# A change to a kernel

A Trainium2 kernel in raw Bass. Each change is traced through the code before it is run; then its result is given, and at the end why.

## The inputs

From the reference program:

~~~python
kernel_name = 'mk_xattn_ffn_d1_seqx_r8_694b48'
~~~

The reference program's inputs, by name, type and shape:

~~~text
x: float32 [8, 256, 128]
ctx_2048: float32 [8, 512, 256]
L0_xattn_w_qkv: float32 [384, 128]
L0_xattn_w_proj: float32 [128, 128]
L0_xattn_b_proj: float32 [128]
L0_ffn_conf_w: float32 [8, 128]
L0_ffn_conf_b: float32 [8]
L0_ffn_gate_w: float32 [8, 512, 128]
L0_ffn_up_w: float32 [8, 512, 128]
L0_ffn_down_w: float32 [8, 128, 512]
L0_ffn_wealth: float32 [8]
~~~

## The kernel

This version passes the check below. Parts that the changes do not touch are left out, as marked.

~~~python
from contextlib import ExitStack
import numpy as np
import concourse.bass as bass
from concourse import mybir
F32 = mybir.dt.float32
F32R = mybir.dt.float32r
I32 = mybir.dt.int32
ALU = mybir.AluOpType
ACT = mybir.ActivationFunctionType
AX = mybir.AxisListType
P = 128
B, N, C = 8, 256, 128
NC_ = 512
HEADS, D = 16, 8
QT = N // P
CT = NC_ // P
KT = CT + QT
KEYS = KT * P
TILES = B * QT
G = 4
T = HEADS // G
QUADS = B * T
ROWS = 32
SCALE = float(D) ** -0.5
EPS = 1e-5
E, I = 8, 512
IC = I // P
BANK = 512
def wait_for(engine, sem, value):
    if not isinstance(value, int) or value > 0:
        engine.wait_ge(sem, value)
def layernorm(vec, act, src, dst, stats, aggr, rstd, done):
    stats_in, aggr_in, std_in, rstd_in, norm_out = done
    def vector_stats():
        for i in range(TILES):
            vec.bn_stats(stats[:, i, :], src[:, i, :])\
               .then_inc(stats_in, 1)
        for i in range(TILES):
            vec.wait_ge(stats_in, i + 1)
            vec.bn_aggr(aggr[:, i, :], stats[:, i, :]).then_inc(aggr_in, 1)
    def scalar_std(eps):
        act.wait_ge(aggr_in, TILES)
        act.activation(rstd[:, 0, :], aggr[:, :, 1], ACT.Sqrt, bias=eps, scale=1.0).then_inc(std_in, 1)
    def vector_norm(i, first=False):
        if first:
            vec.wait_ge(std_in, 1)
            vec.reciprocal(rstd[:, 1, :], rstd[:, 0, :]).then_inc(rstd_in, 1)
            vec.wait_ge(rstd_in, 1)
        vec.tensor_scalar(dst[:, i, :], src[:, i, :], aggr[:, i, 0:1], rstd[:, 1, i:i + 1],
                          ALU.subtract, ALU.mult).then_inc(norm_out, 1)
    return vector_stats, scalar_std, vector_norm
XUNITS = 2 * KT
MUNITS = G + G // 2
GROUPS = 6
OWN = NC_
RING = 3
PAIR = G // 2
TILE = P // 2
STEP = 4
MAX_ROW = 3
def attend(nc, m, d):
    with ExitStack() as ctx:
        sem = lambda name: ctx.enter_context(nc.semaphore(name))
        sb = lambda name, shape, dt=F32: ctx.enter_context(nc.sbuf_tensor(name, shape, dt))
        psum = lambda name, banks=1: ctx.enter_context(nc.psum_tensor(name, [P, banks * BANK], F32))
        x_in, w_in, bias_in, proj_in = [sem(f"x_in{i}") for i in range(2)], sem("w_in"), sem("bias_in"), sem("proj_in")
        keysT_in, values_in = [sem(f"keysT_in{i}") for i in range(2)], [sem(f"values_in{i}") for i in range(2)]
        ident_zero, ident_done, const_done = sem("ident_zero"), sem("ident_done"), sem("const_done")
        blocks_zero, rows_const, mask_ready = sem("blocks_zero"), sem("rows_const"), sem("mask_ready")
        values_const, maxes_const = sem("values_const"), sem("maxes_const")
        stats_in, aggr_in, std_in, rstd_in, norm_out = [sem(n) for n in ("ln1_stats", "ln1_aggr", "ln1_std", "ln1_rstd", "ln1_norm")]
        xt_filled, xt_copied = sem("xt_filled"), sem("xt_copied")
        kq_filled, kq_copied = sem("kq_filled"), sem("kq_copied")
        v_filled, v_copied = sem("v_filled"), sem("v_copied")
        ctx_split, own_split, own_first = sem("ctx_split"), sem("own_split"), sem("own_first")
        bias_added = sem("bias_added")
        rows_in, max_in = [sem(f"rows_in{t}") for t in range(T)], [sem(f"max_in{t}") for t in range(T)]
        values_ready = sem("values_ready")
        max_filled, max_done, rowmax_ready, split_max = sem("max_filled"), sem("max_done"), sem("rowmax_ready"), sem("split_max")
        maxT_filled, maxT_copied = sem("maxT_filled"), sem("maxT_copied")
        exp_filled, exp_done = sem("exp_filled"), sem("exp_done")
        pv_filled, pv_copied = sem("pv_filled"), sem("pv_copied")
        out_filled, rsum_ready, out_done = sem("out_filled"), sem("rsum_ready"), sem("out_done")
        attnT_filled, attnT_copied = sem("attnT_filled"), sem("attnT_copied")
        proj_filled, proj_done = sem("proj_filled"), sem("proj_done")
        stats, aggr = sb("ln1_stats_sb", [P, TILES, 6]), sb("ln1_aggr_sb", [P, TILES, 2])
        warm = sb("warm", [P, 2])
        rstd = sb("ln1_rstd_sb", [P, 2, TILES])
        xn, xnT = sb("xn", [P, TILES, C]), sb("xnT", [P, N])
        wqkv, wproj, bias = sb("wqkv", [P, 3 * C]), sb("wproj", [P, C]), sb("bias", [P, C])
        ident_r = sb("ident_r", [P, P], F32R)
        raw = sb("raw", [P, 2, NC_ + 2 * N])
        parts = sb("parts", [P, 2, 2, NC_ + 2 * N], F32R)
        keys = sb("keys", [P, T, KEYS], F32R)
        masked = sb("masked", [P, 2, 2, PAIR, N])
        head_hot, mask = sb("head_hot", [P, HEADS]), sb("mask", [P, PAIR])
        blocks = sb("blocks", [P, T, PAIR, N], F32R)
        ctx_v, own_v = sb("ctx_v_sb", [P, 2, CT, C]), sb("own_v", [P, 2, QT, C])
        value_cols = sb("value_cols", [P, T, KT, G, ROWS])
        max_part, rowmax = sb("max_part", [P, 2, 2, 2, PAIR, QT]), sb("rowmax", [P, 2, G, QT])
        maxes, maxT = sb("maxes", [P, 2, QT, P], F32R), sb("maxT", [2 * G, 2, N], F32R)
        probs = [sb(f"probs{i}", [P, KT, G, N]) for i in range(2)]
        pv_sb, rsum = sb("pv_sb", [P, N]), sb("rsum", [P, 2, QT, G, 1])
        attn, attnT = sb("attn", [P, QT, C]), sb("attnT", [P, QT, P])
        max_ps = [psum(f"max_ps{i}", 2) for i in range(2)]
        ring_ps = [psum(f"ring_ps{i}") for i in range(RING)]
        pv_ps = psum("pv_ps")
        parts_f, keys_f, blocks_f, maxT_f = [a[:].bitcast(F32) for a in (parts, keys, blocks, maxT)]
        FIRST = 2 * QT
        block = ctx.enter_context(nc.Block())
        def steps(step):
            for s in range(-2, QUADS + 2):
                step(s, *divmod(s, T))
        has_scores = lambda s: 0 <= s < QUADS
        turns = [("xT", 0), ("kq", 0), ("v", 0), ("xT", 1)]
        for s in range(-2, QUADS + 2):
            b, r = divmod(s, T)
            later = 0 <= b < B - 2
            turns += [("exp", s * XUNITS + u) for u in range(2) if has_scores(s)]
            turns += [("proj", b - 1)] if r == 1 and b >= 1 else [("kq", b + 2)] if r == 2 and b + 2 < B else []
            turns += [("exp", s * XUNITS + u) for u in range(2, 4) if has_scores(s)]
            turns += [("max", s + 1)] if has_scores(s + 1) else []
            turns += [("exp", s * XUNITS + u) for u in range(4, 8) if has_scores(s)]
            turns += [("out", s - 1)] if 1 <= s <= QUADS else []
            turns += [("exp", s * XUNITS + u) for u in range(8, XUNITS) if has_scores(s)]
            turns += [("attnT", b - 1)] if r == 0 and b >= 1 else [("xT", b + 2)] if r == 1 and later else \
                [("v", b + 2)] if r == 2 and b + 2 < B else []
        turn = {unit: n for n, unit in enumerate(turns)}
        taken = {"exp": (exp_done, 1), "max": (maxT_copied, 1), "out": (out_done, 1), "attnT": (attnT_copied, 1),
                 "proj": (proj_done, 1), "xT": (xt_copied, 1), "kq": (kq_copied, 2), "v": (v_copied, 1)}
        def bank(kind, index):
            return ring_ps[turn[kind, index] % RING]
        def free_bank(pe, kind, index):
            n = turn[kind, index]
            if n >= RING:
                before, count = turns[n - RING]
                sem, parts_each = taken[before]
                pe.wait_ge(sem, parts_each * (count + 1))
            return ring_ps[n % RING]
        def load_keysT(engine, c):
            engine.dma_start(raw[:, c % 2, 0:NC_], d["ctx_kT"][c]).then_inc(keysT_in[c % 2], 16)
        def spread_blocks(engine, q):
            c, t = divmod(q, T)
            for j, part in enumerate((0, 0, 1)):
                engine.dma_start(blocks_f[j::STEP, t], masked[ROWS * t:ROWS * (t + 1), c % 2, part])\
                      .then_inc(rows_in[t], 16)
        def mask_queries(engine, c, part):
            spread = [P, PAIR, N]
            return engine.tensor_tensor(masked[:, c % 2, part],
                                        parts_f[:, c % 2, part, KEYS:KEYS + N].unsqueeze(1).to_broadcast(spread),
                                        mask[:].unsqueeze(2).to_broadcast(spread), ALU.mult)
        rows_spread = lambda q: 16 * (6 + 7 * (q // T))
        @block.sync
        def _(sp):
            def load_values(c):
                sp.dma_start(ctx_v[:, c % 2], d["ctx_v"][c].rearrange("(t p) f -> p t f", p=P)).then_inc(values_in[c % 2], 16)
            def spread_rows(q):
                c, t = divmod(q, T)
                high, rest = parts_f[:, c % 2, 0], parts_f[:, c % 2, 1]
                head = slice(ROWS * t, ROWS * (t + 1))
                for j, part in enumerate((high, rest, high)):
                    sp.dma_start(keys_f[j::STEP, t, :], part[head, 0:KEYS]).then_inc(rows_in[t], 16)
                if q:
                    spread_blocks(sp, q)
                if c:
                    sp.dma_start(blocks_f[MAX_ROW::ROWS, t], blocks_f[MAX_ROW + STEP::ROWS, t])\
                      .then_inc(rows_in[t], 16)
            x_view = d["x"].rearrange("b (t p) c -> p (b t) c", p=P)
# ... lines 169 to 172 left out
            load_values(0)
            sp.dma_start(bias[:], d["b_proj"].rearrange("(a c) -> a c", a=1).to_broadcast([P, C])).then_inc(bias_in, 16)
            sp.dma_start(wproj[:], d["w_projT"]).then_inc(proj_in, 16)
            load_values(1)
# ... lines 177 to 184 left out
            def step(s, b, r):
                if r == 0 and 0 <= b < B - 2:
                    sp.wait_ge(ctx_split, 2 * b + 2)
                    load_keysT(sp, b + 2)
                if r == 1 and 0 <= b < B - 2:
                    sp.wait_ge(values_ready, 2 * T * (b + 1))
                    load_values(b + 2)
                if has_scores(s + 1):
                    sp.wait_ge(maxT_copied, s + 2)
                    q = (s + 1) % T
                    sp.dma_start(blocks_f[MAX_ROW::ROWS, q], maxT_f[:, (s + 1) % 2, :]).then_inc(max_in[q], 16)
                if 4 <= s < 4 + 2 * E:
                    e, (w, src) = (s - 4) % E, ((m.gate, "gateT"), (m.up, "upT"))[(s - 4) // E]
                    sp.dma_start(w[:, e, :], d[src][e]).then_inc(m.gate_up_in, 16)
                if has_scores(s) and s + T < QUADS:
                    c = (s + T) // T
                    sp.wait_ge(ctx_split, 2 * c + 2)
                    sp.wait_ge(own_split, 4 * c)
                    sp.wait_ge(exp_filled, (s + 1) * XUNITS)
                    spread_rows(s + T)
            steps(step)
        @block.gpsimd
        def _(pool):
            heads = lambda ap: ap.rearrange("p k (g d) -> p k g d", d=D)
            def split(done, before, c, cols):
                pool.tensor_copy(parts[:, c % 2, 0, cols], raw[:, c % 2, cols]).then_inc(done, 1)
                pool.wait_ge(done, before + 1)
                pool.tensor_tensor(parts[:, c % 2, 1, cols], raw[:, c % 2, cols], parts[:, c % 2, 0, cols], ALU.subtract)\
                    .then_inc(done, 1)
            def split_context(c):
                pool.wait_ge(keysT_in[c % 2], 16 * (c // 2 + 1))
                if c >= 2:
                    for t in range(T):
                        pool.wait_ge(rows_in[t], rows_spread(T * (c - 2)))
                split(ctx_split, 2 * c, c, slice(0, NC_))
            def split_own(c):
                pool.wait_ge(kq_copied, 2 * c + 2)
                split(own_split, 4 * c - 4, c, slice(OWN, OWN + 2 * N))
                for part in range(2):
                    pool.wait_ge(own_split, 4 * c - 3 + part)
                    mask_queries(pool, c, part).then_inc(own_split, 1)
            def fill_values(q):
                c, t = divmod(q, T)
                cols = slice(G * D * t, G * D * (t + 1))
                if t == 0:
                    pool.wait_ge(values_in[c % 2], 16 * (c // 2 + 1))
                    pool.wait_ge(v_copied, c + 1)
                pool.tensor_copy(value_cols[:, t, 0:CT, :, 0:D], heads(ctx_v[:, c % 2, :, cols])).then_inc(values_ready, 1)
                pool.tensor_copy(value_cols[:, t, CT:KT, :, 0:D], heads(own_v[:, c % 2, :, cols])).then_inc(values_ready, 1)
            def add_bias(c):
                pool.wait_ge(norm_out, QT * (c + 1))
                tiles = m.x[:, QT * c:QT * (c + 1), :]
                pool.tensor_tensor(tiles, tiles, bias[:].unsqueeze(1).to_broadcast([P, QT, C]), ALU.add)\
                    .then_inc(bias_added, 1)
            pool.memset(m.eps[:], EPS).then_inc(const_done, 1)
            pool.memset(m.ident[:], 0.0).then_inc(ident_zero, 1)
            pool.wait_ge(ident_zero, 1)
            pool.affine_select(out=m.ident[:], in_=m.ident[:], compare_op=ALU.not_equal, fill=1.0, base=0,
                               pattern=[[-1, P]], channel_multiplier=1).then_inc(ident_done, 1)
            for t in range(T):
                pool.memset(blocks[:, t].bitcast(F32), 0.0).then_inc(blocks_zero, 1)
            split_context(0)
            pool.wait_ge(ident_done, 1)
            pool.tensor_copy(ident_r[:], m.ident[:]).then_inc(ident_done, 1)
            pool.memset(maxes[:].bitcast(F32), 0.0).then_inc(maxes_const, 1)
            pool.memset(m.ones[:], 1.0)
            pool.memset(value_cols[:, :, :, :, D:D + 1], 1.0).then_inc(values_const, 1)
            pool.memset(value_cols[:, :, :, :, D + 1:ROWS], 0.0).then_inc(values_const, 1)
            split_context(1)
            for q in range(3):
                fill_values(q)
            pool.wait_ge(bias_in, 16)
            pool.wait_ge(mask_ready, 2)
            def step(s, b, r):
                if has_scores(s + 1):
                    par, q = (s + 1) % 2, s + 1
                    slots = maxes[:, par, :, 0:2 * G].rearrange("p q (a h g) -> p a h g q", a=2, h=2)
                    all_max = rowmax[:, par].rearrange("p (a g) q -> p a g q", a=2)
                    pool.wait_ge(rowmax_ready, q + 1)
                    if q == 0:
                        pool.wait_ge(maxes_const, 1)
                    if q >= 2:
                        pool.wait_ge(maxT_filled, q - 1)
                    pool.tensor_copy(slots[:, :, 0], all_max).then_inc(split_max, 1)
                    pool.wait_ge(split_max, 2 * q + 1)
                    pool.tensor_tensor(slots[:, :, 1], all_max, slots[:, :, 0], ALU.subtract).then_inc(split_max, 1)
                if 0 <= s and s + 3 < QUADS:
                    wait_for(pool, pv_filled, s)
                    fill_values(s + 3)
                if r == 3 and b == -1:
                    split_own(1)
                    add_bias(0)
                    add_bias(1)
                if 0 <= b < B - 2:
                    if r == 1:
                        add_bias(b + 2)
                    if r == 2:
                        split_context(b + 2)
                    if r == 3:
                        split_own(b + 2)
            steps(step)
        @block.scalar
        def _(act):
            def deviation(first, last, done):
                act.wait_ge(aggr_in, last)
                act.activation(rstd[:, 0, first:last], aggr[:, first:last, 1], ACT.Sqrt, bias=m.eps[:], scale=1.0)\
                   .then_inc(std_in, 1)
            def copy_xT(c):
                act.wait_ge(xt_filled, c + 1)
                wait_for(act, v_filled, c)
                act.activation(xnT[:], bank("xT", c)[:, 0:N], ACT.Copy).then_inc(xt_copied, 1)
            def copy_keys_queries(c):
                act.wait_ge(kq_filled, c + 1)
                if c == 2:
                    act.wait_ge(own_first, 2)
                if c > 2:
                    act.wait_ge(own_split, 4 * (c - 2))
                act.activation(raw[:, c % 2, OWN:OWN + N], bank("kq", c)[:, 0:N], ACT.Copy).then_inc(kq_copied, 1)
                act.activation(raw[:, c % 2, OWN + N:OWN + 2 * N], bank("kq", c)[:, N:2 * N], ACT.Copy, scale=SCALE)\
                   .then_inc(kq_copied, 1)
            def copy_values(c):
                act.wait_ge(v_filled, c + 1)
                if c >= 2:
                    act.wait_ge(values_ready, 2 * T * (c - 1))
                act.activation(own_v[:, c % 2], bank("v", c)[:, 0:QT * C].rearrange("p (q c) -> p q c", c=C), ACT.Copy)\
                   .then_inc(v_copied, 1)
            load_keysT(act, 0)
# ... lines 312 to 323 left out
            def step(s, b, r):
                par = s % 2
                for u in range(XUNITS):
                    if u == 4:
                        if r == 2 and b + 2 < B:
                            copy_keys_queries(b + 2)
                        if 1 <= s <= QUADS:
                            act.wait_ge(pv_filled, s)
                            wait_for(act, out_filled, s - 1)
                            act.activation(pv_sb[:], pv_ps[:, 0:N], ACT.Copy).then_inc(pv_copied, 1)
                        if has_scores(s + 1):
                            act.wait_ge(maxT_filled, s + 2)
                            if s + 1 >= 2:
                                act.wait_ge(max_in[(s - 1) % T], 16 * ((s - 1) // T + 1))
                            act.activation(maxT[:, (s + 1) % 2, :], bank("max", s + 1)[0:2 * G, 0:N].bitcast(F32R), ACT.Copy)\
                               .then_inc(maxT_copied, 1)
                    if has_scores(s):
                        if u == 0:
                            wait_for(act, pv_filled, s - 1)
                        k, a = divmod(u, 2)
                        act.wait_ge(exp_filled, s * XUNITS + u + 1)
                        act.activation(probs[par][:, k, PAIR * a:PAIR * (a + 1)],
                                       bank("exp", s * XUNITS + u)[:].rearrange("p (g n) -> p g n", n=N), ACT.Exp).then_inc(exp_done, 1)
                if r == 0 and b >= 1:
                    act.wait_ge(attnT_filled, b)
                    wait_for(act, proj_filled, b - 1)
                    act.activation(attnT[:], bank("attnT", b - 1)[:, 0:QT * P].rearrange("p (q n) -> p q n", n=P), ACT.Copy)\
                       .then_inc(attnT_copied, 1)
                if r == 1 and 0 <= b < B - 2:
                    copy_xT(b + 2)
                if r == 2 and b + 2 < B:
                    copy_values(b + 2)
            steps(step)
        @block.vector
        def _(vec):
            def statistics(first, last):
                for i in range(first, last):
                    vec.bn_stats(stats[:, i, :], m.x[:, i, :]).then_inc(stats_in, 1)
                for i in range(first, last):
                    vec.wait_ge(stats_in, i + 1)
                    vec.bn_aggr(aggr[:, i, :], stats[:, i, :]).then_inc(aggr_in, 1)
            def inverse(first, last, count):
                vec.wait_ge(std_in, count)
                vec.reciprocal(rstd[:, 1, first:last], rstd[:, 0, first:last]).then_inc(rstd_in, 1)
                vec.wait_ge(rstd_in, count)
            def normalize_x(c):
                for i in range(QT * c, QT * (c + 1)):
                    vec.tensor_scalar(xn[:, i, :], m.x[:, i, :], aggr[:, i, 0:1], rstd[:, 1, i:i + 1],
                                      ALU.subtract, ALU.mult).then_inc(norm_out, 1)
            def reduce_unit(q, w):
                par = q % 2
                vec.wait_ge(max_filled, q * MUNITS + w + 1)
                if w < G:
                    g, i = divmod(w, QT)
                    out, bank = max_part[:, par, 0, :, g, i], max_ps[w % 2][:].rearrange("p (a n) -> p a n", n=NC_)
                else:
                    out, bank = max_part[:, par, 1, :, w - G], max_ps[w % 2][:].rearrange("p (a q n) -> p a q n", a=2, n=N)
                vec.reduce_max(out, bank, axis=AX.X).then_inc(max_done, 1)
            def row_maxima(q):
                par = q % 2
                vec.wait_ge(max_done, q * MUNITS + MUNITS)
                wait_for(vec, split_max, 2 * (q - 1))
                merged = max_part[:, par].rearrange("p k a g q -> p k (a g) q")
                vec.tensor_tensor(rowmax[:, par], merged[:, 0], merged[:, 1], ALU.max)\
                   .then_inc(rowmax_ready, 1)
            def normalize(q):
                t, par = q % T, q % 2
                quad_out = bank("out", q)[:, 0:QT * P].rearrange("p (q g k) -> p q g k", q=QT, g=G)
                vec.wait_ge(out_filled, q + 1)
                vec.reciprocal(rsum[:, par], quad_out[:, :, :, D:D + 1]).then_inc(rsum_ready, 1)
                vec.wait_ge(rsum_ready, q + 1)
                if t == 0:
                    wait_for(vec, attnT_filled, q // T)
                vec.tensor_tensor(attn[:, :, G * D * t:G * D * (t + 1)].rearrange("p q (g k) -> p q g k", g=G),
                                  quad_out[:, :, :, 0:D], rsum[:, par].to_broadcast([P, QT, G, D]), ALU.mult)\
                   .then_inc(out_done, 1)
            vec.memset(keys[:].bitcast(F32), -1.0).then_inc(rows_const, 1)
            vec.wait_ge(x_in[0], 16)
            statistics(0, FIRST)
            inverse(0, FIRST, 1)
            normalize_x(0)
            normalize_x(1)
            vec.wait_ge(x_in[1], 16)
            vec.wait_ge(ident_done, 1)
            vec.tensor_reduce(head_hot[:], m.ident[:].rearrange("p (h d) -> p h d", d=D), axis=AX.X, op=ALU.add)\
               .then_inc(mask_ready, 1)
            vec.wait_ge(mask_ready, 1)
            vec.tensor_reduce(mask[:], head_hot[:].rearrange("p (t g) -> p g t", g=PAIR), axis=AX.X, op=ALU.add)\
               .then_inc(mask_ready, 1)
            statistics(FIRST, FIRST + 4)
            vec.wait_ge(mask_ready, 2)
            own = slice(OWN, OWN + 2 * N)
            vec.wait_ge(kq_copied, 2)
            vec.tensor_copy(parts[:, 0, 0, own], raw[:, 0, own]).then_inc(own_first, 1)
            vec.wait_ge(own_first, 1)
            vec.tensor_tensor(parts[:, 0, 1, own], raw[:, 0, own], parts[:, 0, 0, own], ALU.subtract).then_inc(own_first, 1)
            for part in range(2):
                vec.wait_ge(own_first, part + 1)
                mask_queries(vec, 0, part).then_inc(own_first, 1)
            statistics(FIRST + 4, TILES)
            inverse(FIRST, TILES, 2)
            def step(s, b, r):
                for w in range(MUNITS):
                    if has_scores(s + 2):
                        reduce_unit(s + 2, w)
                    if w == 1 and r == 1 and b >= 1:
                        vec.wait_ge(proj_filled, b)
                        vec.wait_ge(bias_added, b)
                        tiles = m.x[:, QT * (b - 1):QT * b, :]
                        vec.tensor_tensor(tiles, bank("proj", b - 1)[:, 0:QT * C].rearrange("p (q c) -> p q c", c=C), tiles,
                                          ALU.add)\
                           .then_inc(proj_done, 1)
                    if w == 1 and r == 0 and 0 <= b < B - 2:
                        normalize_x(b + 2)
                    if w == 3 and 1 <= s <= QUADS:
                        normalize(s - 1)
                if has_scores(s + 2):
                    row_maxima(s + 2)
            steps(step)
        @block.tensor
        def _(pe):
            def transpose_x(c):
                pe.wait_ge(norm_out, QT * (c + 1))
                ps = free_bank(pe, "xT", c)
                for q in range(QT):
                    mm = pe.transpose(ps[:, q * P:(q + 1) * P], xn[:, QT * c + q, :], m.ident[:])
                mm.then_inc(xt_filled, 1)
            def project_keys_queries(c):
                pe.wait_ge(xt_copied, c + 1)
                ps = free_bank(pe, "kq", c)
                pe.matmul(ps[:, 0:N], wqkv[:, C:2 * C], xnT[:], start=True, stop=True)
                pe.matmul(ps[:, N:2 * N], wqkv[:, 0:C], xnT[:], start=True, stop=True).then_inc(kq_filled, 1)
            def project_values(c):
                ps = free_bank(pe, "v", c)
                for q in range(QT):
                    mm = pe.matmul(ps[:, q * C:(q + 1) * C], xnT[:, q * P:(q + 1) * P], wqkv[:, 2 * C:3 * C],
                                   start=True, stop=True)
                mm.then_inc(v_filled, 1)
            def max_half(q, w, a):
                t, rows = q % T, slice(TILE * a, TILE * (a + 1))
                if w == 0 and a:
                    pe.wait_ge(rows_in[t], rows_spread(q))
                if a:
                    wait_for(pe, max_done, q * MUNITS + w - 1)
                if w < G:
                    g, i = divmod(w, QT)
                    mm = pe.matmul(max_ps[w % 2][:, a * BANK:(a + 1) * BANK], blocks[rows, t, g, i * P:(i + 1) * P],
                                   keys[rows, t, 0:NC_], start=True, stop=True)
                else:
                    for i in range(QT):
                        first = a * BANK + i * N
                        mm = pe.matmul(max_ps[w % 2][:, first:first + N], blocks[rows, t, w - G, i * P:(i + 1) * P],
# ... lines 476 to 478 left out
            def transpose_maxima(q):
                pe.wait_ge(split_max, 2 * q + 2)
                ps = free_bank(pe, "max", q)[:].bitcast(F32R)
                for i in range(QT):
                    mm = pe.transpose(ps[:, i * P:(i + 1) * P], maxes[:, q % 2, i, :], ident_r[:])
                mm.then_inc(maxT_filled, 1)
            def exp_unit(q, u):
                t, (k, a) = q % T, divmod(u, 2)
                rows = slice(TILE * a, TILE * (a + 1))
                if u == 0:
                    pe.wait_ge(max_in[t], 16 * (q // T + 1))
                ps = free_bank(pe, "exp", q * XUNITS + u)
                pe.matmul(ps[:], keys[rows, t, k * P:(k + 1) * P], blocks[rows, t], start=True, stop=True)\
                  .then_inc(exp_filled, 1)
            def pv_tile(q, k):
                t = q % T
                if k == 0:
                    pe.wait_ge(values_ready, 2 * q + 2)
                    wait_for(pe, pv_copied, q)
                pe.wait_ge(exp_done, q * XUNITS + 2 * (k + 1))
                for g in range(G):
                    mm = pe.matmul(pv_ps[ROWS * g:ROWS * (g + 1), 0:N], value_cols[:, t, k, g, :],
                                   probs[q % 2][:, k, g, :], start=(k == 0), stop=(k == KT - 1))
                if k == KT - 1:
                    mm.then_inc(pv_filled, 1)
            def transpose_out(q):
                pe.wait_ge(pv_copied, q + 1)
                ps = free_bank(pe, "out", q)
                for i in range(QT):
                    mm = pe.transpose(ps[:, i * P:(i + 1) * P], pv_sb[:, i * P:(i + 1) * P], m.ident[:])
                mm.then_inc(out_filled, 1)
            def transpose_attention(b):
                pe.wait_ge(out_done, T * (b + 1))
                ps = free_bank(pe, "attnT", b)
                for i in range(QT):
                    mm = pe.transpose(ps[:, i * P:(i + 1) * P], attn[:, i, :], m.ident[:])
                mm.then_inc(attnT_filled, 1)
            def project_out(b):
                pe.wait_ge(attnT_copied, b + 1)
                ps = free_bank(pe, "proj", b)
                for i in range(QT):
                    mm = pe.matmul(ps[:, i * C:(i + 1) * C], attnT[:, i, :], wproj[:], start=True, stop=True)
                mm.then_inc(proj_filled, 1)
            pe.wait_ge(ident_done, 1)
# ... lines 523 to 531 left out
            def step(s, b, r):
                for i in range(GROUPS):
                    if i == 1:
                        if r == 1 and b >= 1:
                            project_out(b - 1)
                        if r == 2 and b + 2 < B:
                            project_keys_queries(b + 2)
                    if i == 2 and has_scores(s + 1):
                        transpose_maxima(s + 1)
                    for a in range(2):
                        if has_scores(s + 2):
                            max_half(s + 2, i, 1 - a)
                        if has_scores(s):
                            exp_unit(s, 2 * i + a)
                    if i == 3 and 1 <= s <= QUADS:
                        transpose_out(s - 1)
                    if i == 5:
                        if r == 0 and b >= 1:
                            transpose_attention(b - 1)
                        if r == 1 and 0 <= b < B - 2:
                            transpose_x(b + 2)
                        if r == 2 and b + 2 < B:
                            project_values(b + 2)
                    if i == 1 and has_scores(s - 1):
                        for k in (4, 5):
                            pv_tile(s - 1, k)
                    if i in (3, 5) and has_scores(s):
                        for k in (i - 3, i - 2):
                            pv_tile(s, k)
            steps(step)
class Memory:
    def __init__(self, nc, ctx):
        sb = lambda name, shape, dt=F32: ctx.enter_context(nc.sbuf_tensor(name, shape, dt))
        self.x = sb("x", [P, TILES, C])
        self.gate, self.up = sb("gate", [P, E, I]), sb("up", [P, E, I])
        self.ones = sb("ones", [P, P])
        self.eps = sb("eps_sb", [P, 1])
        self.ident = sb("ident", [P, P])
        self.gate_up_in = ctx.enter_context(nc.semaphore("gate_up_in"))
def build(nc, d, out):
    with ExitStack() as ctx:
        m = Memory(nc, ctx)
        attend(nc, m, d)
        experts(nc, m, d, out)
SLOTS = (2 * TILES * P + E * (P - 1)) // P
SLOTS_PAD = -(-SLOTS // 4) * 4
PICKS = 2 * TILES * P
VECTOR_SLOTS = 5 * TILES // 4
CHUNKS = 4
def experts(nc, m, d, out):
    with ExitStack() as ctx:
        sem = lambda name: ctx.enter_context(nc.semaphore(name))
        sb = lambda name, shape, dt=F32: ctx.enter_context(nc.sbuf_tensor(name, shape, dt))
        psum = lambda name: ctx.enter_context(nc.psum_tensor(name, [P, BANK], F32))
# ... lines 586 to 608 left out
        h_dram = nc.dram_tensor("h_rows", (TILES * P, C), F32, kind="Internal").ap()
        outs_dram = nc.dram_tensor("pick_outs", (PICKS + SLOTS_PAD * P, C), F32, kind="Internal").ap()
# ... lines 611 to 618 left out
        before = sb("before", [P, P])
# ... lines 620 to 635 left out
        pair, pair2 = sb("pair", [P, TILES, E, E]), sb("pair2", [P, TILES, E, E])
# ... lines 637 to 661 left out
        CONSTS = 8
        block = ctx.enter_context(nc.Block())
        def slots(engine, step, last):
            for j in range(8):
                step(*divmod(j, 4))
            with engine.Fori(2, SLOTS_PAD // 4 - 1) as i:
                for r in range(4):
                    step(i, r)
            for r in range(last - (SLOTS_PAD - 4)):
                step(SLOTS_PAD // 4 - 1, r)
        def exists(i, r, shift):
            return not isinstance(i, int) or 0 <= 4 * i + r + shift < SLOTS_PAD
        def hot_slot(engine, k):
            return engine.tensor_scalar(slot_hot[:, k, :], slot_of[:], slot[:, k:k + 1], pick_id[:, k:k + 1],
                                        ALU.is_equal, ALU.mult)
        @block.sync
        def _(sp):
# ... lines 679 to 696 left out
        def _(pool):
# ... lines 698 to 723 left out
            def load(r):
                pool.indirect_dma_start(x_in[:, r, :], None, h_dram,
                                        bass.IndirectOffsetOnAxis(ap=source_now[:, r:r + 1], axis=0))\
                    .then_inc(x_loaded[r], 16)
            def step(i, r):
                j = 4 * i + r
                before2, before1 = (r - 2) % 4, (r - 1) % 4
                if exists(i, r, 3):
                    pool.wait_ge(xT_filled, j + 1)
                    pool.wait_ge(source_copied, j + 4)
                if exists(i, r, -2):
                    pool.wait_ge(y_copied, j - 1)
                    pool.wait_ge(target_copied, j - 1)
                if exists(i, r, -5):
                    pool.wait_ge(y_stored[before1], (i + (r - 5) // 4 + 1) * 16)
                if exists(i, r, 4):
                    pool.tensor_copy(source_now[:, r:r + 1], source[:, bass.ds(j + 4, 1)]).then_inc(source_copied, 1)
                if exists(i, r, -1):
                    pool.tensor_copy(target_now[:, before1:before1 + 1], target[:, bass.ds(j - 1, 1)])\
                        .then_inc(target_copied, 1)
                if exists(i, r, 3):
                    load((r + 3) % 4)
                if exists(i, r, -2):
                    pool.indirect_dma_start(outs_dram,
                                            bass.IndirectOffsetOnAxis(ap=target_now[:, before2:before2 + 1], axis=0),
                                            y_out[:, before2, :], None).then_inc(y_stored[before2], 16)
            for r in range(4):
                pool.tensor_copy(source_now[:, r:r + 1], source[:, r:r + 1]).then_inc(source_copied, 1)
# ... lines 752 to 756 left out
        def _(act):
            _, scalar_std, _ = layernorm(None, act, m.x, h, stats, aggr, rstd, ln)
            scalar_std(m.eps[:])
            for k in range(4):
                act.wait_ge(ht_filled, k + 1)
                act.activation(hT[:, k * BANK:(k + 1) * BANK], t_ps[k % 2][:], ACT.Copy).then_inc(ht_copied, 1)
            act.wait_ge(logits_done, 1)
            act.activation(bids[:], z[:], ACT.Sigmoid).then_inc(conf_done, 1)
            act.wait_ge(gap_ready, 2)
            act.activation(weight[:], gap[:], ACT.Sigmoid).then_inc(weights_done, 1)
            def step(i, r):
                j = 4 * i + r
                if exists(i, r, 0):
                    act.wait_ge(gate_filled, j + 1)
                    wait_for(act, act_done, j - 1)
                    act.activation(silu[:, r % 2, :], gate_ps[r % 2][:], ACT.Silu).then_inc(silu_done, 1)
                if exists(i, r, -1):
                    act.wait_ge(actT_filled, j)
                    wait_for(act, y_filled, j - 2)
                    act.activation(hiddenT[:, (r - 1) % 2], at_ps[(r - 1) % 2][:].rearrange("p (c n) -> p c n", n=P),
                                   ACT.Copy).then_inc(actT_copied, 1)
            slots(act, step, SLOTS_PAD + 1)
            n = TILES // CHUNKS
# ... lines 780 to 785 left out
        def _(vec):
            vector_stats, _, vector_norm = layernorm(vec, None, m.x, h, stats, aggr, rstd, ln)
            vector_stats()
            for i in range(TILES):
# ... lines 790 to 793 left out
            vec.wait_ge(logits_filled, 1)
            over_tiles = lambda ap: ap.unsqueeze(1).to_broadcast([P, TILES, E])
            vec.tensor_tensor(z[:], up_ps[1][:, 0:TILES * E].rearrange("p (t e) -> p t e", e=E),
                              over_tiles(conf_all[:, 0, :]), ALU.add).then_inc(logits_done, 1)
            steps = [0]
            def then(op):
                steps[0] += 1
                op.then_inc(route, 1)
                vec.wait_ge(route, steps[0])
            vec.wait_ge(conf_done, 1)
            then(vec.tensor_tensor(bids[:], bids[:], over_tiles(conf_all[:, 1, :]), ALU.mult))
            pairs = [P, TILES, E, E]
            this, other = bids[:].unsqueeze(3).to_broadcast(pairs), bids[:].unsqueeze(2).to_broadcast(pairs)
            vec.wait_ge(mask_ready, 2)
            vec.wait_ge(const_ready, CONSTS)
            vec.tensor_tensor(pair2[:], other, this, ALU.is_gt)
            then(vec.tensor_tensor(pair[:], other, this, ALU.is_equal))
            then(vec.tensor_tensor(pair[:], pair[:], earlier[:].unsqueeze(1).to_broadcast(pairs), ALU.mult))
            then(vec.tensor_tensor(pair[:], pair[:], pair2[:], ALU.add))
            then(vec.tensor_reduce(rank[:], pair[:], axis=AX.X, op=ALU.add))
            vec.tensor_scalar(picks[:, 0:TILES, :], rank[:], 1.5, None, ALU.is_lt).then_inc(picks_ready, 1)
            for k in range(2):
                op = vec.tensor_scalar(top[:, k], rank[:], float(k), None, ALU.is_equal)
            then(op)
            for k in range(2):
                op = vec.tensor_tensor(picked[:, k], top[:, k], bids[:], ALU.mult)
            then(op)
            then(vec.tensor_reduce(best[:, :, :, 0], picked[:], axis=AX.X, op=ALU.add))
# ... lines 822 to 824 left out
            then(vec.tensor_copy(count[:], t_ps[0][:, TILES * E:(TILES + 1) * E]))
            then(vec.tensor_tensor(full[:], count[:].unsqueeze(2).to_broadcast([P, E, TILES]), tile_start[:], ALU.is_gt))
            then(vec.tensor_reduce(tiles_of[:], full[:], axis=AX.X, op=ALU.add))
            then(vec.tensor_tensor(before_e[:], earlier[:], tiles_of[:].unsqueeze(1).to_broadcast([P, E, E]), ALU.mult))
            then(vec.tensor_reduce(first[:], before_e[:], axis=AX.X, op=ALU.add))
            then(vec.scalar_tensor_tensor(place[:], over_tiles(first[:]), float(P),
                                          t_ps[0][:, 0:TILES * E].rearrange("p (t e) -> p t e", e=E),
                                          ALU.mult, ALU.add))
            for k in range(2):
                op = vec.tensor_tensor(picked[:, k], top[:, k], place[:], ALU.mult)
            then(op)
            then(vec.tensor_reduce(row_f[:], picked[:], axis=AX.X, op=ALU.add))
            then(vec.tensor_copy(row[:], row_f[:].rearrange("p k t -> p (k t)")))
            vec.tensor_scalar(lane_i[:], row[:], P - 1, None, ALU.bitwise_and)
            then(vec.tensor_scalar(slot_i[:], row[:], P.bit_length() - 1, None, ALU.logical_shift_right))
            vec.tensor_copy(slot[:], slot_i[:]).then_inc(lanes_ready, 1)
            vec.tensor_copy(lane[:], lane_i[:]).then_inc(lanes_ready, 1)
            vec.wait_ge(lanes_ready, 2)
            for k in range(2 * TILES):
                vec.tensor_scalar(lane_hot[:, k, :], lane_index[:], lane[:, k:k + 1], None, ALU.is_equal)\
                   .then_inc(one_lane, 1)
                if k < VECTOR_SLOTS:
                    hot_slot(vec, k).then_inc(one_slot, 1)
            then(vec.tensor_tensor(end[:], first[:], tiles_of[:], ALU.add))
            then(vec.tensor_tensor(ended[:], slot_index[:], end[0:1].unsqueeze(1).to_broadcast([1, SLOTS_PAD, E]), ALU.is_ge))
            then(vec.tensor_reduce(slot_e[:], ended[:, :, 0:E - 1], axis=AX.X, op=ALU.add))
            vec.tensor_copy(table[:], slot_e[:]).then_inc(table_ready, 1)
            vec.wait_ge(picks_found, 1)
            then(vec.tensor_copy(found[:], gate_ps[0][:, 0:SLOTS_PAD]))
            vec.scalar_tensor_tensor(spare[:], found[:], 0.0, spare_id[:], ALU.is_equal, ALU.mult)
            then(vec.tensor_scalar(second[:], found[:], float(TILES * P) + 0.5, float(TILES * P), ALU.is_gt, ALU.mult))
            vec.scalar_tensor_tensor(target[:], spare[:], -1.0, found[:], ALU.add, ALU.add).then_inc(sources_ready, 1)
            then(vec.tensor_tensor(token[:], found[:], second[:], ALU.subtract))
            vec.tensor_scalar(source[:], token[:], -1.0, 0.0, ALU.add, ALU.max).then_inc(sources_ready, 1)
            def copy_xT(j, r):
                vec.wait_ge(xT_filled, j + 1)
                wait_for(vec, up_filled, j - 1)
                vec.tensor_copy(xT[:, r % 2, :], xT_ps[:, 0:P]).then_inc(xT_copied, 1)
            def step(i, r):
                j = 4 * i + r
                if exists(i, r, 0):
                    vec.wait_ge(silu_done, j + 1)
                    vec.wait_ge(up_filled, j + 1)
                    wait_for(vec, actT_filled, j - 1)
                    vec.tensor_tensor(hidden[:, r % 2, :], up_ps[r % 2][:], silu[:, r % 2, :], ALU.mult)\
                       .then_inc(act_done, 1)
                if exists(i, r, 1):
                    copy_xT(j + 1, r + 1)
                if exists(i, r, -2):
                    vec.wait_ge(y_filled, j - 1)
                    if not isinstance(i, int) or j >= 6:
                        vec.wait_ge(y_stored[(r - 2) % 4], (i if r >= 2 else i - 1) * 16)
                    vec.tensor_copy(y_out[:, (r - 2) % 4, :], y_ps[:, 0:C]).then_inc(y_copied, 1)
            copy_xT(0, 0)
            slots(vec, step, SLOTS_PAD + 2)
            for t in range(TILES):
# ... lines 881 to 884 left out
                for k in range(2):
                    if k:
                        vec.wait_ge(summed, 2 * t + 1)
                    vec.scalar_tensor_tensor(m.x[:, t, :], y_in[:, k, t, :], weight[:, k, t, :], m.x[:, t, :],
                                             ALU.mult, ALU.add).then_inc(summed, 1)
        @block.tensor
        def _(pe):
            def logits(k):
                for i in range(4 * k, 4 * k + 4):
                    mm = pe.matmul(up_ps[1][:, i * E:(i + 1) * E], hT[:, i * P:(i + 1) * P], conf_w[:], start=True, stop=True)
                return mm
# ... lines 896 to 934 left out
            def expert(j):
                return pe.value_load(table[0:1, bass.ds(j, 1)], min_val=0, max_val=E - 1)
            def transpose_x(i, r, shift):
                j, r4 = 4 * i + r + shift, (r + shift) % 4
                pe.wait_ge(x_loaded[r4], (i + (r + shift) // 4) * 16 + 16)
                wait_for(pe, xT_copied, j)
                pe.transpose(xT_ps[:, 0:P], x_in[:, r4, :], m.ident[:]).then_inc(xT_filled, 1)
            def step(i, r):
                j = 4 * i + r
                if exists(i, r, 0):
                    e = expert(j)
                    pe.wait_ge(xT_copied, j + 1)
                    wait_for(pe, silu_done, j - 1)
                    pe.matmul(gate_ps[r % 2][:], xT[:, r % 2, :], m.gate[:, bass.ds(e, 1), :].rearrange("p a i -> p (a i)"),
                              start=True, stop=True).then_inc(gate_filled, 1)
                    wait_for(pe, act_done, j - 1)
                    pe.matmul(up_ps[r % 2][:], xT[:, r % 2, :], m.up[:, bass.ds(e, 1), :].rearrange("p a i -> p (a i)"),
                              start=True, stop=True).then_inc(up_filled, 1)
                if exists(i, r, 1):
                    transpose_x(i, r, 1)
                if exists(i, r, -2):
                    e = expert(j - 2)
                    pe.wait_ge(actT_copied, j - 1)
                    wait_for(pe, y_copied, j - 2)
                    for c in range(IC):
                        mm = pe.matmul(y_ps[:, 0:C], hiddenT[:, r % 2, c, :],
                                       down[:, bass.ds(e, 1), c, :].rearrange("p a h -> p (a h)"),
                                       start=(c == 0), stop=(c == IC - 1))
                    mm.then_inc(y_filled, 1)
                if exists(i, r, -1):
                    pe.wait_ge(act_done, j)
                    wait_for(pe, actT_copied, j - 2)
                    for c in range(IC):
                        mm = pe.transpose(at_ps[(r - 1) % 2][:, c * P:(c + 1) * P],
                                          hidden[:, (r - 1) % 2, c * P:(c + 1) * P], m.ident[:])
                    mm.then_inc(actT_filled, 1)
            transpose_x(0, 0, 0)
            slots(pe, step, SLOTS_PAD + 2)
def kernel(x, ctx_2048, L0_xattn_w_qkv, L0_xattn_w_proj, L0_xattn_b_proj, L0_ffn_conf_w, L0_ffn_conf_b,
# ... lines 974 to 985 left out
    d = {k: nc.dram_tensor(f"{k}_dram", a.shape, mybir.dt.from_np(a.dtype), kind="ExternalInput").ap() for k, a in arrays.items()}
    out = nc.dram_tensor("out_dram", (B, N, C), F32, kind="ExternalOutput").ap()
# ... lines 988 to 991 left out
~~~

## The check

Each version is built for the chip and then run in the instruction-level simulator with its race detector on. The run must end, and the outputs must be finite and agree with the reference within bounds. A version can fail by a data race, a semaphore race, a deadlock, NaN or inf, wrong values, a read of memory that it has not written, or a refusal by the build. The simulator fills memory that was never written with NaN and refuses most reads of bytes that still belong to an earlier tile. The race detector takes semaphore waits and drains, with what follows from them, as order. Queue order serves between TensorE's matmuls and transposes, except in the row-tile case below; on another engine it does not order a compute instruction's write after an earlier compute instruction's read, whatever the distance. It also counts as data races, when nothing orders them, two engines on one PSUM bank and 32-partition quadrant, reads included; two matmuls from different row tiles of one tiling mode into one bank and quadrant; and two Pool instructions in which different Q7 cores both read or both write the same 16 partitions, the cores being counted from each operand's start partition. A wait on an engine's compute instruction covers its earlier compute instructions. Most reads of SBUF or PSUM bytes last written under another tensor's name are refused, padding included.

## Change 1, to the kernel above

~~~diff
--- before.py
+++ after.py
@@ -80,7 +80,7 @@
         maxT_filled, maxT_copied = sem("maxT_filled"), sem("maxT_copied")
         exp_filled, exp_done = sem("exp_filled"), sem("exp_done")
         pv_filled, pv_copied = sem("pv_filled"), sem("pv_copied")
-        out_filled, rsum_ready, out_done = sem("out_filled"), sem("rsum_ready"), sem("out_done")
+        out_filled, out_copied, rsum_ready, out_done = sem("out_filled"), sem("out_copied"), sem("rsum_ready"), sem("out_done")
         attnT_filled, attnT_copied = sem("attnT_filled"), sem("attnT_copied")
         proj_filled, proj_done = sem("proj_filled"), sem("proj_done")
         stats, aggr = sb("ln1_stats_sb", [P, TILES, 6]), sb("ln1_aggr_sb", [P, TILES, 2])
@@ -100,7 +100,8 @@
         max_part, rowmax = sb("max_part", [P, 2, 2, 2, PAIR, QT]), sb("rowmax", [P, 2, G, QT])
         maxes, maxT = sb("maxes", [P, 2, QT, P], F32R), sb("maxT", [2 * G, 2, N], F32R)
         probs = [sb(f"probs{i}", [P, KT, G, N]) for i in range(2)]
-        pv_sb, rsum = sb("pv_sb", [P, N]), sb("rsum", [P, 2, QT, G, 1])
+        pv_sb, out_sb = sb("pv_sb", [P, N]), sb("out_sb", [P, QT, G, ROWS])
+        rsum = sb("rsum", [P, QT, G, 1])
         attn, attnT = sb("attn", [P, QT, C]), sb("attnT", [P, QT, P])
         max_ps = [psum(f"max_ps{i}", 2) for i in range(2)]
         ring_ps = [psum(f"ring_ps{i}") for i in range(RING)]
@@ -126,7 +127,7 @@
             turns += [("attnT", b - 1)] if r == 0 and b >= 1 else [("xT", b + 2)] if r == 1 and later else \
                 [("v", b + 2)] if r == 2 and b + 2 < B else []
         turn = {unit: n for n, unit in enumerate(turns)}
-        taken = {"exp": (exp_done, 1), "max": (maxT_copied, 1), "out": (out_done, 1), "attnT": (attnT_copied, 1),
+        taken = {"exp": (exp_done, 1), "max": (maxT_copied, 1), "out": (out_copied, 1), "attnT": (attnT_copied, 1),
                  "proj": (proj_done, 1), "xT": (xt_copied, 1), "kq": (kq_copied, 2), "v": (v_copied, 1)}
         def bank(kind, index):
             return ring_ps[turn[kind, index] % RING]
@@ -236,6 +237,16 @@
                 tiles = m.x[:, QT * c:QT * (c + 1), :]
                 pool.tensor_tensor(tiles, tiles, bias[:].unsqueeze(1).to_broadcast([P, QT, C]), ALU.add)\
                     .then_inc(bias_added, 1)
+            def normalize(q):
+                t = q % T
+                pool.wait_ge(out_copied, q + 1)
+                if t == 0:
+                    wait_for(pool, attnT_filled, q // T)
+                pool.tensor_scalar(rsum[:], out_sb[:, :, :, D:D + 1], -1.0, None, ALU.pow).then_inc(rsum_ready, 1)
+                pool.wait_ge(rsum_ready, q + 1)
+                pool.tensor_tensor(attn[:, :, G * D * t:G * D * (t + 1)].rearrange("p q (g k) -> p q g k", g=G),
+                                   out_sb[:, :, :, 0:D], rsum[:].to_broadcast([P, QT, G, D]), ALU.mult)\
+                    .then_inc(out_done, 1)
             pool.memset(m.eps[:], EPS).then_inc(const_done, 1)
             pool.memset(m.ident[:], 0.0).then_inc(ident_zero, 1)
             pool.wait_ge(ident_zero, 1)
@@ -271,6 +282,8 @@
                 if 0 <= s and s + 3 < QUADS:
                     wait_for(pool, pv_filled, s)
                     fill_values(s + 3)
+                if 1 <= s <= QUADS:
+                    normalize(s - 1)
                 if r == 3 and b == -1:
                     split_own(1)
                     add_bias(0)
@@ -344,6 +357,11 @@
                         act.wait_ge(exp_filled, s * XUNITS + u + 1)
                         act.activation(probs[par][:, k, PAIR * a:PAIR * (a + 1)],
                                        bank("exp", s * XUNITS + u)[:].rearrange("p (g n) -> p g n", n=N), ACT.Exp).then_inc(exp_done, 1)
+                    if u == 7 and 1 <= s <= QUADS:
+                        act.wait_ge(out_filled, s)
+                        wait_for(act, out_done, s - 1)
+                        act.activation(out_sb[:], bank("out", s - 1)[:, 0:QT * P].rearrange("p (q g k) -> p q g k", q=QT, g=G),
+                                       ACT.Copy).then_inc(out_copied, 1)
                 if r == 0 and b >= 1:
                     act.wait_ge(attnT_filled, b)
                     wait_for(act, proj_filled, b - 1)
@@ -386,17 +404,6 @@
                 merged = max_part[:, par].rearrange("p k a g q -> p k (a g) q")
                 vec.tensor_tensor(rowmax[:, par], merged[:, 0], merged[:, 1], ALU.max)\
                    .then_inc(rowmax_ready, 1)
-            def normalize(q):
-                t, par = q % T, q % 2
-                quad_out = bank("out", q)[:, 0:QT * P].rearrange("p (q g k) -> p q g k", q=QT, g=G)
-                vec.wait_ge(out_filled, q + 1)
-                vec.reciprocal(rsum[:, par], quad_out[:, :, :, D:D + 1]).then_inc(rsum_ready, 1)
-                vec.wait_ge(rsum_ready, q + 1)
-                if t == 0:
-                    wait_for(vec, attnT_filled, q // T)
-                vec.tensor_tensor(attn[:, :, G * D * t:G * D * (t + 1)].rearrange("p q (g k) -> p q g k", g=G),
-                                  quad_out[:, :, :, 0:D], rsum[:, par].to_broadcast([P, QT, G, D]), ALU.mult)\
-                   .then_inc(out_done, 1)
             vec.memset(keys[:].bitcast(F32), -1.0).then_inc(rows_const, 1)
             vec.wait_ge(x_in[0], 16)
             statistics(0, FIRST)
@@ -435,8 +442,6 @@
                            .then_inc(proj_done, 1)
                     if w == 1 and r == 0 and 0 <= b < B - 2:
                         normalize_x(b + 2)
-                    if w == 3 and 1 <= s <= QUADS:
-                        normalize(s - 1)
                 if has_scores(s + 2):
                     row_maxima(s + 2)
             steps(step)
~~~

### Trace

1. Hunks in order.
 - Semaphore `out_copied` is added.
 - SBUF `out_sb` [128,2,4,32] is added. `rsum` loses its parity dimension and becomes [128,2,4,1].
 - `taken["out"]` moves from `out_done` to `out_copied`, so it gates reuse of a `ring_ps` bank.
 - Pool gains `normalize(q)`: `ALU.pow` into `rsum`, then a multiply into `attn`. It is called once per step, after `fill_values`.
 - ScalarE at `u == 7` copies `bank("out", s - 1)` into `out_sb`.
 - VectorE loses `normalize` and its call at `w == 3`.

2. Space and semaphores. `out_sb` takes 2*4*32*4 = 1024 bytes per partition, and `rsum` shrinks from 64 to 32. The tensors of `attend` come to about 141 KB and `Memory` to about 42 KB, against roughly 208 KiB usable, so there is ample room. One more semaphore is added to some sixty. No PSUM tensor is added.

3. Operand legality. GpSimd cannot touch PSUM, as the Trainium skill's PSUM page states. The old source `quad_out` was PSUM. The Pool instructions now read `out_sb[:, :, :, D:D + 1]`, `out_sb[:, :, :, 0:D]` and `rsum[:]` and write `rsum` and `attn`, all SBUF. Shapes: the pow maps [128,2,4,1] to [128,2,4,1]; the multiply has [128,2,4,8] for both inputs, and its output `attn[:, :, 32t:32t+32]` splits to (q, g=4, k=8). The ScalarE copy reads columns 0:256 of one bank, split 2*4*32, which equals the shape of `out_sb`. The Trainium skill does not say whether Pool takes `pow`; nothing printed forbids it, so a small risk stays.

4. Value. Does `pow(x, -1.0)` match the removed reciprocal? Column D of `value_cols` is 1.0 (`values_const` memset), so column 8 of each group of 32 holds the sum of exponentials, which is positive. x to the power -1 is then 1/x, finite. The whole 256 columns of the bank are written by the two transposes of `pv_sb`, so the copy of all 32 columns per group reads no unwritten word.

5. PSUM ring. In step s the turns run exp 4..7, out(s-1) at n, exp 8 at n+1, exp 9 at n+2, exp 10 at n+3.
 - `free_bank(out)` waits for exp 5 (n-3): `exp_done >= 12s+6`.
 - exp 8 waits for exp 6, and exp 9 for exp 7.
 - exp 10 waits for `out_copied >= (s-1)+1 = s`.
 The bank's only reader is now the ScalarE copy, which increments exactly that semaphore and itself waits `act.wait_ge(out_filled, s)`. No two engines are on the bank together. At the end, s = 32 has out(31) at k and attnT(7) at k+1, which waits for exp 10 of s = 31. proj(7) at k+2 waits for exp 11. Both are done by ScalarE.

6. Does the ScalarE copy block something that PE needs to produce `out_filled`? PE at `i == 3` issues exp 6 and exp 7, then `transpose_out(s-1)`. That needs `pv_copied >= s`, incremented at ScalarE's `u == 4`, before `u == 7`. ScalarE handles exp 7 first and then waits for `out_filled`. PE reaches exp 10 only afterwards, and ScalarE's copy needs nothing from exp 8 onward. This ring closes without a cycle.

7. `out_done` loop. At step s ScalarE waits `out_done >= s-1`, that is Pool's `normalize(s-2)` in Pool step s-1, which waits for `out_copied >= s-1` from ScalarE step s-1. By numbers:
 - s = 1: the wait is on 0 and skipped; the copy gives `out_copied` = 1; `normalize(0)` gives `out_done` = 1.
 - s = 2: the wait for 1 is met.
 - s = 17: the wait for 16 is met by Pool step 16.
 - s = 32: the wait for 31 is met by Pool step 31, and Pool step 32 runs `normalize(31)`.
 The dependency always goes to the previous step.

8. Could Pool be held before `normalize(s-1)` by something that needs it? In step s Pool first waits for `rowmax_ready >= s+2` (VectorE step s-1) and `maxT_filled >= s` (PE step s-2). It then waits for `pv_filled >= s`, reached by PE step s at `i == 1`. At r == 1, `fill_values(4(b+1))` needs `v_copied >= b+2`, made in ScalarE step (b-1, 2), and a load issued in sync step (b-1, 1), or for b = 0 by sync's `load_values(1)` before its steps. All are earlier than ScalarE's `u == 7`.

9. The other direction: does work after Pool's `normalize` come late?
 - PE at `i == 2` of step s+1 needs `split_max >= 2(s+2)+2`, made at the head of Pool step s+1. Pool reaches it once ScalarE passed `u == 7` of step s, which needs only PE's `i == 3` of step s.
 - VectorE `row_maxima(s+2)` waits for `split_max` 2(s+1), from Pool step s-1.
 - `split_own(b+2)` at r == 3 feeds the sync queue in step 4(b+1), one step later.
 - ScalarE's `copy_values(b+2)` waits for `values_ready` 8(b+1), reached by Pool step 4b.
 No cycle appears.

10. Block ends, r == 0. `transpose_attention(b-1)` at `i == 5` waits for `out_done >= 4b = s`, from `normalize(s-1)` in the same step. That needs only PE's `i == 3` and ScalarE's `u == 7`. For t == 0, step s = 4b+1, Pool waits for `attnT_filled >= b`, from PE step 4b. This covers the overwrite of `attn` against the PE read.

11. Single-buffered `rsum` on Pool: is the pow of q ordered after the multiply of q-1 that reads it? Queue order alone does not serve. Pool waits for `out_copied >= q+1`; the ScalarE copy of q, at s = q+1, waited for `out_done >= q`, incremented by the multiply of q-1. The chain orders it. Inside one call, `pool.wait_ge(rsum_ready, q + 1)` orders write before read.

12. Single `out_sb`: both Pool reads of q-1 precede or are the instruction behind `out_done` = q, for which the copy of q waits. The Pool reads wait for `out_copied`. All new Pool operands start at partition 0, so each Q7 core stays on its own 16 partitions.

13. Waits removed from VectorE: `out_filled`, `rsum_ready`, `attnT_filled`. Did they order another VectorE write?
 - `reduce_unit(q, 0)` rewrites `max_part[:, q%2]`, read by `row_maxima(q-2)`. It waits for `max_filled` 6q+1, whose matmul waited for `max_done >= 6q-1`, that is `reduce_unit(q-1, 4)`, issued after `row_maxima(q-2)`.
 - `rowmax` is guarded by `split_max`.
 - The projection add uses `proj_filled` and `bias_added`, and `normalize_x` writes fresh tiles.
 None leaned on the removed waits. Part of `max_half` is left out, but the printed `wait_for(pe, max_done, ...)` is what matters.

14. Wait values: `out_copied`, `out_done` and `rsum_ready` each have one incrementing queue, and every wait is a monotone count. No wait can be met by a foreign increment. The expert phase names none of the new tensors.

15. Weighing. The riskiest new access is the pow into the one-copy `rsum`, closed by `wait_for(act, out_done, s - 1)` ahead of the copy that increments `out_copied`. Next is the Pool `pow` itself, legal as far as the printed material shows. The forecast is that the version passes, with a refusal of `pow` on Pool as the remaining doubt.

Verdict before the run: it passes the check (chance of passing: 87 in 100).

### Result

The version was refused by the build.

~~~text
AssertionError: tensor_scalar on nc.gpsimd: op0=pow and op1=bypass must each be one of bypass, add, subtract, mult, max, min, is_equal, is_gt, is_ge, is_le, is_lt, the Pool engine's TENSOR_SCALAR op set (neuron-cc: NCC_IXCG966 "Instruction engine check failed (Pool)"; a bit-vector op pair is a Vector-engine-only form there, NCC_IBIR766). not_equal and the bit-vector ops run on nc.vector.tensor_scalar; divide, pow, mod and abs_max on neither engine's tensor_scalar
  line 298, in _: steps(step)
  line 114, in steps: step(s, *divmod(s, T))
  line 286, in step: normalize(s - 1)
  line 245, in normalize: pool.tensor_scalar(rsum[:], out_sb[:, :, :, D:D + 1], -1.0, None, ALU.pow).then_inc(rsum_ready, 1)
~~~

## Trying a fix

The message says that Pool's TENSOR_SCALAR op set lacks `pow`: op0 is `pow`, op1 is `bypass`. Change 1 put `pool.tensor_scalar(rsum[:], out_sb[:, :, :, D:D + 1], -1.0, None, ALU.pow)` in `normalize`, and the first call, at s = 1, stops the build. Trace steps 3 and 15 held it only as a small risk. The message allows `pow` and `divide` on neither engine's `tensor_scalar`, so the same form on VectorE is no cure. The repair has to supply 1/x another way. The kernel already built `vec.reciprocal`, so VectorE takes that small operation, reading `out_sb` after `out_copied` and incrementing `rsum_ready`. The multiply stays on Pool and the bank release on ScalarE. No other printed `tensor_scalar` uses `pow` or runs on Pool.

~~~diff
--- before.py
+++ after.py
@@ -243,5 +243,4 @@
                 if t == 0:
                     wait_for(pool, attnT_filled, q // T)
-                pool.tensor_scalar(rsum[:], out_sb[:, :, :, D:D + 1], -1.0, None, ALU.pow).then_inc(rsum_ready, 1)
                 pool.wait_ge(rsum_ready, q + 1)
                 pool.tensor_tensor(attn[:, :, G * D * t:G * D * (t + 1)].rearrange("p q (g k) -> p q g k", g=G),
@@ -405,4 +404,7 @@
                 vec.tensor_tensor(rowmax[:, par], merged[:, 0], merged[:, 1], ALU.max)\
                    .then_inc(rowmax_ready, 1)
+            def invert_sums(q):
+                vec.wait_ge(out_copied, q + 1)
+                vec.reciprocal(rsum[:], out_sb[:, :, :, D:D + 1]).then_inc(rsum_ready, 1)
             vec.memset(keys[:].bitcast(F32), -1.0).then_inc(rows_const, 1)
             vec.wait_ge(x_in[0], 16)
@@ -443,4 +445,6 @@
                     if w == 1 and r == 0 and 0 <= b < B - 2:
                         normalize_x(b + 2)
+                    if w == 3 and 1 <= s <= QUADS:
+                        invert_sums(s - 1)
                 if has_scores(s + 2):
                     row_maxima(s + 2)
~~~

No `pow` remains. The reciprocal of q follows `out_copied` q+1, hence `out_done` q and Pool's last read of `rsum`; the next copy into `out_sb` waits for `out_done` q+1, which follows the reciprocal through `rsum_ready`. The new risk is a cycle: VectorE at w == 3 waits for ScalarE's `u == 7`. Of the step's reductions PE needs only 0 to 3 through `i == 5`, and at r == 1 the projection add of w == 1, all issued earlier, so none appears. A fault hidden behind the build refusal remains possible, but a pass is likely. Chance of passing: 90 in 100.

The patched version passed the check.

The run confirms that the build accepts the version without the Pool `pow`, and that it passes the simulator and race detector; it was not run on a chip. The patch cures the fault for the check. It gives up the reciprocal's move off VectorE, which at `w == 3` now waits for ScalarE's copy, where the original waited for the PE's `out_filled`; `w == 4` would do too. "or runs on Pool" overlooks the engine-generic `hot_slot`, likely called on Pool in left-out lines, with permitted ops.

## Why change 1 failed

A Pool `tensor_scalar` takes both its ops from a fixed set, and the builder asserts this while it traces the call, before any simulation. The rule comes from the message. Before the change no op had to be in that set for this value: VectorE computed 1/x with the dedicated `vec.reciprocal`, straight from the bank.

On a chip. The build refuses this version, so no program exists and nothing reaches a chip.

The trace in hindsight. Step 3 went wrong. It checked memories and shapes of the Pool operands, then left the op with "nothing printed forbids it, so a small risk stays", closing on the absence of a rule. Step 4 treated `pow` only as arithmetic, and step 15 called it legal as far as the printed material shows while ranking it second to a race that was already closed. The printed code gave a warning, though not the rule itself: the removed lines used `vec.reciprocal`, no other line shown uses `ALU.pow`, and the `tensor_tensor` calls printed for Pool stay with `ALU.subtract`, `ALU.add` and `ALU.mult`. Someone who knows Pool's TENSOR_SCALAR op set could decide the case from the one new line.

The ring and `out_done` chains in steps 5 to 7 agree with the pass of the patched version, which leaves those waits unchanged. The chain for `rsum` in step 11 carries over, with its writer now on VectorE behind the same `out_copied` count.

To carry over. When a change puts an ALU op on an engine, whether it moves the op there or replaces a dedicated instruction such as `reciprocal` by it, check the op against the set allowed for that exact instruction on that engine: `tensor_scalar` refuses `pow` on Pool and on VectorE alike. Where the op is refused, the small dedicated instruction can stay on VectorE while the rest moves.
